# A change to a kernel

A Trainium2 kernel in Tile for eight cores. Each change is traced through the code before it is run; then its result is given, and at the end why.

## The inputs

From the reference program:

~~~python
kernel_name = 'mk_metaformer_d1_conv_nchw384_0df0a3'
~~~

The reference program's inputs, by name, type and shape, before any split over the cores:

~~~text
x: bfloat16 [8, 384, 32, 32]
L0_conv_qkv_w: bfloat16 [384, 1152]
L0_conv_qkv_b: bfloat16 [1152]
L0_conv_proj_w: bfloat16 [384, 384]
L0_conv_proj_b: bfloat16 [384]
L0_conv_mlp_w1: bfloat16 [2, 192]
L0_conv_mlp_b1: bfloat16 [192]
L0_conv_mlp_w2: bfloat16 [192, 8]
L0_conv_mlp_b2: bfloat16 [8]
L0_ffn_W1: bfloat16 [1536, 384]
L0_ffn_b1: bfloat16 [1536]
L0_ffn_W2: bfloat16 [384, 1536]
L0_ffn_b2: bfloat16 [384]
~~~

## The kernel

This version passes the check below. Lines that stand in the diff are not repeated here, as marked.

~~~python
# ... lines 1 to 18 stand in the diff
    qkv_w, qkv_b = ins["L0_conv_qkv_w"], ins["L0_conv_qkv_b"]
    proj_w, proj_b = ins["L0_conv_proj_w"], ins["L0_conv_proj_b"]
    mw1, mb1, mw2 = ins["L0_conv_mlp_w1"], ins["L0_conv_mlp_b1"], ins["L0_conv_mlp_w2"]
# ... lines 22 to 123 stand in the diff
        nc.vector.tensor_copy(gr4[:], gr[:].unsqueeze(1).broadcast_to([1, 4, 32]))
        tp2 = psM.tile([128, 512], F, name="tp2", tag="mi")
        nc.tensor.matmul(tp2[:, 0:1], lhsT=fl(gr4[:]), rhs=onesf[0:1, 0:1], start=True, stop=True)
# ... lines 127 to 288 stand in the diff
            else:
# ... lines 290 to 329 stand in the diff
~~~

## The check

Each version is built for the chip and then run in the instruction-level simulator with its race detector on. The run must end, and the outputs must be finite and agree with the reference within bounds. A version can fail by a data race, a semaphore race, a deadlock, NaN or inf, wrong values, a read of memory that it has not written, or a refusal by the build. The simulator fills memory that was never written with NaN and refuses most reads of bytes that still belong to an earlier tile. Tile gives a tile its slot at its first write; tiles of one tag take their slots in the order in which the code first writes them, while other ready work may be reordered; a deadlock over slots is found when the kernel is built.

## Change 1, to the kernel above

~~~diff
--- before.py
+++ after.py
@@ -1,18 +1,25 @@
 from contextlib import ExitStack
+import ml_dtypes
 import numpy as np
 import concourse.bass as bass
 from concourse import mybir
-from concourse.masks import make_identity
+from concourse.libnrt import PhysicalAddress, get_dma_mask_from_physical, logical_to_physical_core_id
 F = mybir.dt.float32
 B = mybir.dt.bfloat16
 ACT = mybir.ActivationFunctionType
 ALU = mybir.AluOpType
 AX = mybir.AxisListType
+ET = mybir.EngineType
 LIM = 127.99999
+SC = 48.0 ** -0.5
 def input_shard_spec():
     return {"x": (("core_a", "core_b", "hbm"), None, None, None)}
 def fl(ap):
     return ap.rearrange("p a b -> p (a b)")
+def _consts():
+    u, cc = np.meshgrid(31.0 - np.arange(63), 31.0 - np.arange(64), indexing="ij")
+    rel = np.stack([u.reshape(-1), cc.reshape(-1)]).astype(ml_dtypes.bfloat16)
+    return rel
 def kernel(tc, ins, outs):
     nc = tc.nc
     x = ins["x"]
@@ -22,102 +29,152 @@
     W1, b1, W2, b2 = ins["L0_ffn_W1"], ins["L0_ffn_b1"], ins["L0_ffn_W2"], ins["L0_ffn_b2"]
     egrid = nc.dram_tensor("egrid", [8, 4032], B)
     pidm = nc.inline_tensor(np.array([[1.0]] * 5 + [[0.0]] * 3, dtype=np.float32), "ffnmask")
+    reld = nc.inline_tensor(_consts(), "reltab")
+    idd = nc.inline_tensor(np.eye(128, dtype=np.float32), "ident")
     pid = nc.sync.partition_id()
     with tc.sbuf_pool(name="c", bufs=1) as c, tc.sbuf_pool(name="w", bufs=2) as w, \
-            tc.psum_pool(name="s", bufs=2) as psS, tc.psum_pool(name="pv", bufs=1) as psV, \
+            tc.psum_pool(name="s", bufs=2) as psS, tc.psum_pool(name="pv", bufs=2) as psV, \
             tc.psum_pool(name="mi", bufs=2) as psM, ExitStack() as st:
         early = st.enter_context(ExitStack())
         ep = early.enter_context(tc.sbuf_pool(name="early", bufs=1))
+        rel = ep.tile([2, 4032], B, name="rel")
+        nc.sync.dma_start(out=rel[:], in_=reld[:, :])
+        w1s = c.tile([2, 192], B, name="w1s")
+        nc.scalar.dma_start(out=w1s[:], in_=mw1[:, :])
+        mbb = c.tile([128, 2], B, name="mbb")
+        nc.scalar.dma_start(out=mbb[:, 0:1], in_=mb1[0:128].unsqueeze(1))
+        for e in range(2):
+            nc.scalar.dma_start(out=mbb[64 * e:64 * e + 64, 1:2], in_=mb1[128:192].unsqueeze(1))
         xt = c.tile([128, 3, 1024], B, name="xt")
-        nc.sync.dma_start(out=xt[:], in_=x[0].rearrange("(k p) h w -> p k (h w)", p=128))
-        w1s = c.tile([33, 192], B, name="w1s")
-        nc.vector.memset(w1s[:], 0.0)
-        nc.scalar.dma_start(out=w1s[0:1], in_=mw1[0:1, :])
-        nc.scalar.dma_start(out=w1s[32:33], in_=mw1[1:2, :])
-        mb1b = c.tile([96, 2], B, name="mb1b")
-        nc.scalar.dma_start(out=mb1b[:], in_=mb1[:].rearrange("(k p) -> p k", p=96))
-        mb1f = c.tile([96, 2], F, name="mb1f")
-        nc.vector.tensor_copy(mb1f[:], mb1b[:])
-        w2b = c.tile([96, 2, 8], B, name="w2b")
-        nc.scalar.dma_start(out=w2b[:], in_=mw2[:, :].rearrange("(k p) h -> p k h", p=96))
-        w2f = c.tile([96, 2, 32], F, name="w2f")
-        nc.vector.memset(w2f[:], 0.0)
-        nc.vector.tensor_copy(w2f[:, :, 0:8], w2b[:])
-        wqk = c.tile([128, 3, 2, 8, 64], B, name="wqk")
-        nc.gpsimd.memset(wqk[:], 0.0)
-        for k in range(3):
-            for t in range(2):
-                nc.sync.dma_start(
-                    out=wqk[:, k, t, :, 0:48],
-                    in_=qkv_w[k * 128:(k + 1) * 128, t * 384:(t + 1) * 384].rearrange("p (h d) -> p h d", d=48))
-        wv = c.tile([128, 3, 384], B, name="wv")
-        nc.sync.dma_start(out=wv[:], in_=qkv_w[:, 768:1152].rearrange("(k p) n -> p k n", p=128))
+        xv = x[0].rearrange("(k p) h w -> p k (h w)", p=128)
+        for n in range(2):
+            nc.sync.dma_start(out=xt[:, :, n * 512:(n + 1) * 512], in_=xv[:, :, n * 512:(n + 1) * 512])
+        idf = c.tile([128, 128], F, name="idf")
+        nc.scalar.dma_start(out=idf[:], in_=idd[:, :])
+        wraw = c.tile([128, 3, 1152], B, name="wraw")
+        wqv = qkv_w[:, :].rearrange("(k p) n -> p k n", p=128)
+        nc.sync.dma_start(out=wraw[:], in_=wqv)
+        w2b = c.tile([128, 3, 8], B, name="w2b")
+        nc.vector.memset(w2b[:], 0.0)
+        nc.scalar.dma_start(out=w2b[:, 0], in_=mw2[0:128, :])
+        nc.scalar.dma_start(out=w2b[0:64, 1], in_=mw2[128:192, :])
+        nc.scalar.dma_start(out=w2b[64:128, 2], in_=mw2[128:192, :])
         bqb = c.tile([128, 4], B, name="bqb")
         nc.vector.memset(bqb[:], 0.0)
         for hh in range(2):
             nc.scalar.dma_start(
                 out=bqb[hh * 64:hh * 64 + 48, :],
                 in_=qkv_b[0:384].rearrange("(j e d) -> e d j", e=2, d=48)[hh])
+        bv = c.tile([1, 384], B, name="bv")
+        nc.scalar.dma_start(out=bv[:], in_=qkv_b[768:1152].unsqueeze(0))
+        small = c.tile([128, 18], B, name="small")
+        nc.scalar.dma_start(out=small[:, 0:3], in_=proj_b[:].rearrange("(k p) -> p k", p=128))
+        nc.scalar.dma_start(out=small[:, 3:6], in_=b2[:].rearrange("(k p) -> p k", p=128))
+        nc.scalar.dma_start(out=small[:, 6:18], in_=b1[:].rearrange("(k p) -> p k", p=128))
+        msk = c.tile([128, 1], F, name="msk")
+        nc.sync.dma_start(out=msk[:], in_=pidm[bass.ds(pid, 1), :].broadcast_to([128, 1]))
+        w1t = c.tile([128, 3, 1536], B, name="w1t")
+        nc.sync.dma_start_transpose(out=w1t[:], in_=W1[:, :])
+        w2t = c.tile([128, 12, 384], B, name="w2t")
+        nc.sync.dma_start_transpose(out=w2t[:], in_=W2[:, :])
+        ones = c.tile([128, 128], B, name="ones")
+        nc.vector.memset(ones[:], 1.0)
+        onesf = c.tile([1, 128], F, name="onesf")
+        nc.vector.memset(onesf[:], 1.0)
+        mbf = c.tile([128, 2], F, name="mbf")
+        nc.vector.tensor_copy(mbf[:], mbb[:])
+        hidA = ep.tile([128, 4, 1008], F, name="hidA")
+        hidB = ep.tile([128, 2, 1008], F, name="hidB")
+        for n in range(4):
+            ps = psS.tile([128, 2, 512], F, name="ps", tag="s")
+            for m in range(2):
+                nc.tensor.matmul(ps[:, m, 0:504], lhsT=w1s[:, 0:128],
+                                 rhs=rel[:, n * 1008 + m * 504:n * 1008 + m * 504 + 504], start=True, stop=True)
+            nc.scalar.activation(hidA[:, n].rearrange("p (m f) -> p m f", m=2),
+                                 ps[:, :, 0:504], ACT.Gelu, bias=mbf[:, 0:1], scale=1.0 / 31.0)
+        for n in range(2):
+            ps = psS.tile([128, 2, 512], F, name="ps", tag="s")
+            for m in range(2):
+                for e in range(2):
+                    o = (2 * e + n) * 1008 + m * 504
+                    nc.tensor.matmul(ps[64 * e:64 * e + 64, m, 0:504], lhsT=w1s[:, 128:192],
+                                     rhs=rel[:, o:o + 504], start=True, stop=True, skip_group_check=True)
+            nc.scalar.activation(hidB[:, n].rearrange("p (m f) -> p m f", m=2),
+                                 ps[:, :, 0:504], ACT.Gelu, bias=mbf[:, 1:2], scale=1.0 / 31.0)
+        w2f = c.tile([128, 3, 32], F, name="w2f")
+        nc.vector.memset(w2f[:], 0.0)
+        nc.vector.tensor_copy(w2f[:, :, 0:8], w2b[:])
+        gp = [psV.tile([128, 512], F, name=f"gp{m}", tag="pv") for m in range(2)]
+        for m in range(2):
+            for kc in range(2):
+                for q in range(4):
+                    hid = hidA[:, q] if kc == 0 else hidB[:, q % 2]
+                    nc.tensor.matmul(gp[m][32 * q:32 * q + 32, 0:504], lhsT=w2f[:, 0 if kc == 0 else 1 + q // 2],
+                                     rhs=hid[:, m * 504:m * 504 + 504],
+                                     start=(kc == 0), stop=(kc == 1), skip_group_check=True)
+        nc.scalar.preload_act_table_set("natural_log_exp_and_others")
+        def ln_stats(src, n, eps, sq, tag):
+            sl = slice(n * 512, (n + 1) * 512)
+            mps = psM.tile([128, 512], F, name="mps", tag="mi")
+            vps = psM.tile([128, 512], F, name="vps", tag="mi")
+            for k in range(3):
+                nc.tensor.matmul(mps[:], lhsT=ones[:], rhs=src[:, k, sl], start=(k == 0), stop=(k == 2))
+            for k in range(3):
+                nc.tensor.matmul(vps[:], lhsT=ones[:], rhs=sq[:, k], start=(k == 0), stop=(k == 2))
+            mean = w.tile([128, 512], F, name="mean", tag="mean")
+            nc.vector.tensor_scalar(mean[:], mps[:], 1.0 / 384.0, None, op0=ALU.mult)
+            m2 = w.tile([128, 512], F, name="m2", tag="m2")
+            nc.vector.tensor_tensor(m2[:], mean[:], mean[:], op=ALU.mult)
+            var = w.tile([128, 512], F, name="var", tag="var")
+            nc.vector.scalar_tensor_tensor(var[:], in0=vps[:], scalar=1.0 / 384.0, in1=m2[:],
+                                           op0=ALU.mult, op1=ALU.subtract)
+            nc.vector.tensor_scalar(var[:], var[:], 0.0, eps, op0=ALU.max, op1=ALU.add)
+            nc.scalar.activation(var[:], var[:], ACT.Ln)
+            rs = w.tile([128, 512], B, name="rs", tag="rs")
+            nc.scalar.activation(rs[:], var[:], ACT.Exp, scale=-0.5)
+            return mean, rs
+        def ln_apply(src, dst, n, mean, rs):
+            sl = slice(n * 512, (n + 1) * 512)
+            d = w.tile([128, 3, 512], B, name="d", tag="d")
+            nc.vector.tensor_tensor(d[:], src[:, :, sl], mean[:].unsqueeze(1).broadcast_to([128, 3, 512]), op=ALU.subtract)
+            nc.vector.tensor_tensor(dst[:, :, sl], d[:], rs[:].unsqueeze(1).broadcast_to([128, 3, 512]), op=ALU.mult)
+        xn = c.tile([128, 3, 1024], B, name="xn", tag="xn")
+        sts = []
+        for n in range(2):
+            sq = w.tile([128, 3, 512], B, name="sq", tag="sq")
+            sl = slice(n * 512, (n + 1) * 512)
+            (nc.vector if n == 0 else nc.gpsimd).tensor_tensor(sq[:], xt[:, :, sl], xt[:, :, sl], op=ALU.mult)
+            sts.append(ln_stats(xt, n, 1e-6, sq, str(n)))
+        for n in range(2):
+            ln_apply(xt, xn, n, *sts[n])
+        wqk = [c.tile([128, 3, 2, 2, 64], B, name=f"wqk{j}") for j in range(4)]
+        for j in range(4):
+            nc.gpsimd.memset(wqk[j][:], 0.0)
+            for t in range(2):
+                nc.gpsimd.tensor_copy(wqk[j][:, :, t, :, 0:48],
+                                      wraw[:, :, t * 384 + j * 96:t * 384 + j * 96 + 96].rearrange("p k (e d) -> p k e d", e=2))
         bqf = c.tile([128, 4], F, name="bqf")
         nc.vector.tensor_copy(bqf[:], bqb[:])
-        bv = c.tile([1, 384], B, name="bv")
-        nc.scalar.dma_start(out=bv[:], in_=qkv_b[768:1152].unsqueeze(0))
+        smf = c.tile([128, 18], F, name="smf")
+        nc.vector.tensor_copy(smf[:], small[:])
+        pbf, b2f, b1f = smf[:, 0:3], smf[:, 3:6], smf[:, 6:18]
+        idb = c.tile([128, 128], B, name="idb")
+        nc.vector.tensor_copy(idb[:], idf[:])
+        sel = c.tile([128, 2], B, name="sel")
+        nc.vector.tensor_copy(sel[:, 0:1], idf[:, 48:49])
+        nc.vector.tensor_copy(sel[:, 1:2], idf[:, 112:113])
         wp = c.tile([128, 4, 384], B, name="wp")
         nc.gpsimd.memset(wp[:], 0.0)
         for hh in range(2):
             nc.sync.dma_start(
                 out=wp[hh * 64:hh * 64 + 48],
                 in_=proj_w[:, :].rearrange("(j e d) n -> e d j n", e=2, d=48)[hh])
-        small = c.tile([128, 18], B, name="small")
-        nc.scalar.dma_start(out=small[:, 0:3], in_=proj_b[:].rearrange("(k p) -> p k", p=128))
-        nc.scalar.dma_start(out=small[:, 3:6], in_=b2[:].rearrange("(k p) -> p k", p=128))
-        nc.scalar.dma_start(out=small[:, 6:18], in_=b1[:].rearrange("(k p) -> p k", p=128))
-        smf = c.tile([128, 18], F, name="smf")
-        nc.vector.tensor_copy(smf[:], small[:])
-        pbf, b2f, b1f = smf[:, 0:3], smf[:, 3:6], smf[:, 6:18]
-        w1t = c.tile([128, 3, 1536], B, name="w1t")
-        nc.sync.dma_start_transpose(out=w1t[:], in_=W1[:, :])
-        w2t = c.tile([128, 12, 384], B, name="w2t")
-        nc.sync.dma_start_transpose(out=w2t[:], in_=W2[:, :])
-        msk = c.tile([128, 1], F, name="msk")
-        nc.sync.dma_start(out=msk[:], in_=pidm[bass.ds(pid, 1), :].broadcast_to([128, 1]))
-        ones = c.tile([128, 128], B, name="ones")
-        nc.vector.memset(ones[:], 1.0)
-        onesf = c.tile([128, 128], F, name="onesf")
-        nc.vector.memset(onesf[:], 1.0)
-        idf = c.tile([128, 128], F, name="idf")
-        make_identity(nc, idf[:])
-        idb = c.tile([128, 128], B, name="idb")
-        nc.vector.tensor_copy(idb[:], idf[:])
-        sel = c.tile([128, 2], B, name="sel")
-        nc.vector.tensor_copy(sel[:, 0:1], idf[:, 48:49])
-        nc.vector.tensor_copy(sel[:, 1:2], idf[:, 112:113])
-        rel = ep.tile([33, 4032], B, name="rel")
-        nc.gpsimd.memset(rel[:], 0.0)
-        nc.gpsimd.iota(rel[0:1].rearrange("p (u c) -> p u c", c=64), pattern=[[-1, 63], [0, 64]], base=31,
-                       channel_multiplier=0, allow_small_or_imprecise_dtypes=True)
-        nc.gpsimd.iota(rel[32:33].rearrange("p (u c) -> p u c", c=64), pattern=[[0, 63], [-1, 64]], base=31,
-                       channel_multiplier=0, allow_small_or_imprecise_dtypes=True)
-        hid = ep.tile([96, 2, 4032], F, name="hid")
-        for kc in range(2):
-            for n in range(4):
-                ps = psS.tile([128, 2, 512], F, name="ps", tag="s")
-                for m in range(2):
-                    nc.tensor.matmul(ps[0:96, m, 0:504], lhsT=w1s[:, kc * 96:(kc + 1) * 96],
-                                     rhs=rel[:, n * 1008 + m * 504:n * 1008 + m * 504 + 504], start=True, stop=True)
-                nc.scalar.activation(hid[:, kc, n * 1008:(n + 1) * 1008].rearrange("p (m f) -> p m f", m=2),
-                                     ps[0:96, :, 0:504], ACT.Gelu, bias=mb1f[:, kc:kc + 1], scale=1.0 / 31.0)
-        gp = psV.tile([128, 2, 512], F, name="gp", tag="pv")
+        gm = c.tile([128, 2], F, name="gm")
         for m in range(2):
-            for kc in range(2):
-                for q in range(4):
-                    nc.tensor.matmul(gp[32 * q:32 * q + 32, m, 0:504], lhsT=w2f[:, kc],
-                                     rhs=hid[:, kc, q * 1008 + m * 504:q * 1008 + m * 504 + 504],
-                                     start=(kc == 0), stop=(kc == 1), skip_group_check=True)
-        gm = c.tile([128, 1], F, name="gm")
-        nc.vector.tensor_reduce(gm[:], gp[:, :, 0:504], AX.XY, ALU.max)
+            nc.vector.tensor_reduce(gm[:, m:m + 1], gp[m][:, 0:504], AX.X, ALU.max)
+        nc.vector.tensor_tensor(gm[:, 0:1], gm[:, 0:1], gm[:, 1:2], op=ALU.max)
         tp = psM.tile([128, 512], F, name="tp", tag="mi")
-        nc.tensor.transpose(tp[0:1, 0:128], gm[:], idf[:])
+        nc.tensor.transpose(tp[0:1, 0:128], gm[:, 0:1], idf[:])
         gr = c.tile([1, 32], F, name="gr")
         nc.vector.tensor_reduce(gr[:], tp[0:1, 0:128].rearrange("p (q h) -> p h q", q=4), AX.X, ALU.max)
         gr4 = c.tile([1, 4, 32], F, name="gr4")
@@ -127,162 +184,204 @@
         nbias = c.tile([128, 1], F, name="nbias")
         nc.vector.tensor_scalar(nbias[:], tp2[:, 0:1], -1.0, 66.0, op0=ALU.mult, op1=ALU.add)
         eg = c.tile([128, 2, 504], B, name="eg")
-        nc.scalar.activation(eg[:], gp[:, :, 0:504], ACT.Exp, bias=nbias[:, 0:1])
+        for m in range(2):
+            nc.scalar.activation(eg[:, m], gp[m][:, 0:504], ACT.Exp, bias=nbias[:, 0:1])
         for q in range(4):
-            nc.scalar.dma_start(out=egrid[:, q * 1008:(q + 1) * 1008], in_=fl(eg[32 * q:32 * q + 8]))
+            nc.sync.dma_start(out=egrid[:, q * 1008:(q + 1) * 1008], in_=fl(eg[32 * q:32 * q + 8]))
         early.close()
         att = st.enter_context(ExitStack())
-        esp = att.enter_context(tc.sbuf_pool(name="es", bufs=14, reuse_waits="tile"))
-        ptp = att.enter_context(tc.sbuf_pool(name="pt", bufs=6, reuse_waits="tile"))
+        ptp = att.enter_context(tc.sbuf_pool(name="pt", bufs=20, reuse_waits="tile"))
         ea = att.enter_context(tc.sbuf_pool(name="ea", bufs=1, reuse_waits="tile"))
-        E = [ea.tile([128, 60, 32], B, name=f"E{h}") for h in range(8)]
+        E = [ea.tile([128, 2, 60, 32], B, name=f"E{j}") for j in range(4)]
         for h in range(8):
             for a in range(4):
-                nc.sync.dma_start(out=E[h][32 * a:32 * a + 32],
+                nc.sync.dma_start(out=E[h // 2][32 * a:32 * a + 32, h % 2],
                                   in_=bass.AP(tensor=egrid, offset=h * 4032 + a * 64, ap=[[1, 32], [64, 60], [1, 32]]))
-        def layernorm(src, dst, eps):
-            sq = c.tile([128, 3, 1024], B, name="sq", tag="sq")
+        qT = [ea.tile([128, 1024], B, name=f"qT{j}") for j in range(4)]
+        kT = [ea.tile([128, 1024], B, name=f"kT{j}") for j in range(4)]
+        vs = [ea.tile([128, 8, 2, 64], B, name=f"vs{j}") for j in range(4)]
+        for j in range(4):
+            nc.gpsimd.memset(vs[j][:], 1.0)
+        def rev(n):
+            hi = 1023 - n * 512
+            lo = hi - 512
+            return slice(hi, lo if lo >= 0 else None, -1)
+        def q_proj(j, n):
+            ps = psM.tile([128, 512], F, name="psq", tag="mi")
             for k in range(3):
-                nc.gpsimd.tensor_tensor(sq[:, k], src[:, k], src[:, k], op=ALU.mult)
-            mps = psS.tile([128, 2, 512], F, name="mps", tag="s")
-            vps = psS.tile([128, 2, 512], F, name="vps", tag="s")
-            for n in range(2):
+                nc.tensor.matmul(ps[:], lhsT=fl(wqk[j][:, k, 0]), rhs=xn[:, k, n * 512:(n + 1) * 512],
+                                 start=(k == 0), stop=(k == 2))
+            nc.vector.tensor_scalar(qT[j][:, rev(n)], ps[:], bqf[:, j:j + 1], None, op0=ALU.add)
+        def k_proj(j, n):
+            ps = psM.tile([128, 512], F, name="psk", tag="mi")
+            for k in range(3):
+                nc.tensor.matmul(ps[:], lhsT=fl(wqk[j][:, k, 1]), rhs=xn[:, k, n * 512:(n + 1) * 512],
+                                 start=(k == 0), stop=(k == 2))
+            nc.vector.tensor_copy(kT[j][:, n * 512:(n + 1) * 512], ps[:])
+        def v_proj(j, n):
+            ps = psM.tile([128, 512], F, name="psv", tag="mi")
+            for i in range(4):
+                kt = 4 * n + i
+                o = ps[:, i * 96:(i + 1) * 96]
                 for k in range(3):
-                    nc.tensor.matmul(mps[:, n], lhsT=ones[:], rhs=src[:, k, n * 512:(n + 1) * 512],
-                                     start=(k == 0), stop=(k == 2))
-                for k in range(3):
-                    nc.tensor.matmul(vps[:, n], lhsT=ones[:], rhs=sq[:, k, n * 512:(n + 1) * 512],
-                                     start=(k == 0), stop=(k == 2))
-            mean = c.tile([128, 1024], F, name="mean", tag="mean")
-            nc.vector.tensor_scalar(mean[:], fl(mps[:]), 1.0 / 384.0, None, op0=ALU.mult)
-            m2 = c.tile([128, 1024], F, name="m2", tag="ln")
-            nc.vector.tensor_tensor(m2[:], mean[:], mean[:], op=ALU.mult)
-            var = c.tile([128, 1024], F, name="var", tag="var")
-            nc.vector.scalar_tensor_tensor(var[:], in0=fl(vps[:]), scalar=1.0 / 384.0, in1=m2[:],
-                                           op0=ALU.mult, op1=ALU.subtract)
-            epst = c.tile([128, 1], F, name="epst", tag="epst")
-            nc.vector.memset(epst[:], eps)
-            nc.vector.tensor_scalar(var[:], var[:], 0.0, None, op0=ALU.max)
-            ln = c.tile([128, 1024], F, name="ln", tag="ln")
-            nc.scalar.activation(ln[:], var[:], ACT.Ln, bias=epst[:, 0:1])
-            rs = c.tile([128, 1024], B, name="rs", tag="rs")
-            nc.scalar.activation(rs[:], ln[:], ACT.Exp, scale=-0.5)
+                    nc.tensor.matmul(o, lhsT=xn[:, k, kt * 128:(kt + 1) * 128], rhs=wraw[:, k, 768 + j * 96:864 + j * 96],
+                                     start=(k == 0), stop=False)
+                nc.tensor.matmul(o, lhsT=ones[0:1, :], rhs=bv[:, j * 96:(j + 1) * 96], start=False, stop=True)
+            nc.vector.tensor_copy(vs[j][:, 4 * n:4 * n + 4, :, 0:48],
+                                  ps[:, 0:384].rearrange("p (t e d) -> p t e d", t=4, e=2))
+        oT = [c.tile([128, 1024], B, name=f"oT{j}") for j in range(4)]
+        ous = {}
+        def norm_a(j, n, pv):
+            ou = w.tile([128, 512], B, name="ou", tag="ou")
+            nc.vector.tensor_copy(ou[:], pv[:])
+            ous[j, n] = ou
+        def norm_b(j, n):
+            ou = ous[j, n]
+            lp = psM.tile([128, 512], F, name="lp", tag="mi")
+            for q in range(4):
+                nc.tensor.matmul(lp[:, 2 * q:2 * q + 2], lhsT=ou[:, q * 128:(q + 1) * 128], rhs=sel[:],
+                                 start=True, stop=True, skip_group_check=True)
+            lr = w.tile([128, 8], F, name="lr", tag="lr")
+            nc.vector.reciprocal(lr[:], lp[:, 0:8])
+            lb = w.tile([128, 4, 2, 64], B, name="lb", tag="lb")
+            nc.vector.tensor_copy(lb[:], lr[:].rearrange("p (q e) -> p q e", e=2).unsqueeze(3).broadcast_to([128, 4, 2, 64]))
+            ous[j, n] = (ou, lb)
+        def norm_c(j, n):
+            ou, lb = ous.pop((j, n))
+            rb = psM.tile([128, 512], F, name="rb", tag="mi")
+            for q in range(4):
+                nc.tensor.matmul(rb[:, q * 128:(q + 1) * 128], lhsT=fl(lb[:, q]), rhs=idb[:],
+                                 start=True, stop=True, skip_group_check=True)
+            nc.vector.tensor_tensor(oT[j][:, rev(1 - n)], rb[:], ou[:], op=ALU.mult)
+        def bin_mean1(g, nm1):
+            ps = psM.tile([128, 512], F, name="psb", tag="mi")
             for k in range(3):
-                d = w.tile([128, 1024], B, name="d")
-                nc.vector.tensor_tensor(d[:], src[:, k], mean[:], op=ALU.subtract)
-                nc.vector.tensor_tensor(dst[:, k], d[:], rs[:], op=ALU.mult)
-        xn = c.tile([128, 3, 1024], B, name="xn")
-        layernorm(xt, xn, 1e-6)
-        qT = c.tile([128, 4, 1024], B, name="qT")
-        kT = c.tile([128, 4, 1024], B, name="kT")
-        vs = c.tile([128, 8, 8, 64], B, name="vs")
-        nc.gpsimd.memset(vs[:], 1.0)
-        def qk_proj(j):
-            for t, dst in ((0, qT), (1, kT)):
-                for n in range(2):
-                    ps = psM.tile([128, 512], F, name="psq", tag="mi")
-                    for k in range(3):
-                        nc.tensor.matmul(ps[:], lhsT=wqk[:, k, t, 2 * j:2 * j + 2].rearrange("p e d -> p (e d)"),
-                                         rhs=xn[:, k, n * 512:(n + 1) * 512], start=(k == 0), stop=(k == 2))
-                    if t == 0:
-                        hi = 1023 - n * 512
-                        lo = hi - 512
-                        o = dst[:, j, hi:(lo if lo >= 0 else None):-1]
-                        nc.vector.tensor_scalar(o, ps[:], bqf[:, j:j + 1], None, op0=ALU.add)
-                    else:
-                        nc.vector.tensor_copy(dst[:, j, n * 512:(n + 1) * 512], ps[:])
-        qk_proj(0)
-        for kt in range(8):
-            ps = psM.tile([128, 512], F, name="psv", tag="mi")
-            for k in range(3):
-                nc.tensor.matmul(ps[:, 0:384], lhsT=xn[:, k, kt * 128:(kt + 1) * 128], rhs=wv[:, k],
-                                 start=(k == 0), stop=False)
-            nc.tensor.matmul(ps[:, 0:384], lhsT=ones[0:1, :], rhs=bv[:], start=False, stop=True)
-            nc.vector.tensor_copy(vs[:, kt, :, 0:48], ps[:, 0:384].rearrange("p (h d) -> p h d", d=48))
-        oT = c.tile([128, 4, 1024], B, name="oT")
-        SC = 48.0 ** -0.5
-        for j in range(4):
-            if j < 3:
-                qk_proj(j + 1)
-            pv = psV.tile([128, 2, 512], F, name="pv", tag="pv")
-            for kt in range(8):
+                nc.tensor.matmul(ps[:, 0:307], lhsT=ones[:], rhs=w1t[:, k, g * 307:(g + 1) * 307], start=(k == 0), stop=(k == 2))
+            nc.vector.tensor_reduce(nm1[:, g:g + 1], ps[:, 0:307], AX.X, ALU.add)
+        def bin_mean2(nm2):
+            ps = psM.tile([128, 512], F, name="psb", tag="mi")
+            for k in range(12):
+                nc.tensor.matmul(ps[:, 0:380], lhsT=ones[:], rhs=w2t[:, k, 0:380], start=(k == 0), stop=(k == 11))
+            nc.vector.tensor_reduce(nm2[:, 0:5], ps[:, 0:380].rearrange("p (g f) -> p g f", g=5), AX.X, ALU.add)
+        def bin_scale(nm, cnt):
+            nc.vector.tensor_scalar(nm[:], nm[:], 1.0 / cnt, None, op0=ALU.mult)
+        def bin_apply(wt, g, gs, nm):
+            v = wt[:, :, g * gs:(g + 1) * gs]
+            nc.vector.tensor_scalar(v, v, nm[:, g:g + 1], 1e30, op0=ALU.subtract, op1=ALU.mult)
+            nc.vector.tensor_scalar(v, v, 1.0, -1.0, op0=ALU.min, op1=ALU.max)
+        nm1 = c.tile([128, 5], F, name="nm1")
+        nm2 = c.tile([128, 5], F, name="nm2")
+        t = c.tile([128, 3, 1024], B, name="t")
+        tn = c.tile([128, 3, 1024], B, name="tn", tag="xn")
+        def proj(n, m):
+            ps = psM.tile([128, 512], F, name="psp", tag="mi")
+            sl = slice(n * 512, (n + 1) * 512)
+            for j in range(4):
+                nc.tensor.matmul(ps[:], lhsT=wp[:, j, m * 128:(m + 1) * 128], rhs=oT[j][:, sl],
+                                 start=(j == 0), stop=(j == 3))
+            nc.vector.scalar_tensor_tensor(t[:, m, sl], in0=ps[:], scalar=pbf[:, m:m + 1], in1=xt[:, m, sl],
+                                           op0=ALU.add, op1=ALU.add)
+        l2 = {}
+        def ln2_sq(n):
+            sq = w.tile([128, 3, 512], B, name="sq", tag="sq")
+            sl = slice(n * 512, (n + 1) * 512)
+            nc.vector.tensor_tensor(sq[:], t[:, :, sl], t[:, :, sl], op=ALU.mult)
+            l2[n] = sq
+        def ln2_stats(n):
+            l2[n] = ln_stats(t, n, 1e-5, l2[n], "t")
+        def ln2_apply(n):
+            ln_apply(t, tn, n, *l2[n])
+        units = [(j, n, kt) for j in range(4) for n in range(2) for kt in range(8)]
+        N = len(units)
+        fill = {}
+        def at(step, f, *a):
+            fill.setdefault(step, []).append((f, a))
+        for j in range(1, 4):
+            b0 = 16 * (j - 1)
+            for i, (f, n) in enumerate(((q_proj, 0), (k_proj, 0), (k_proj, 1), (q_proj, 1), (v_proj, 0), (v_proj, 1))):
+                at(b0 + (5 if j == 1 else 3) + 2 * i, f, j, n)
+        for g in range(5):
+            at(17 + 2 * g, bin_mean1, g, nm1)
+        at(27, bin_scale, nm1, 307.0 * 384.0)
+        at(28, bin_mean2, nm2)
+        at(29, bin_scale, nm2, 76.0 * 1536.0)
+        for g in range(5):
+            at(34 + 2 * g, bin_apply, w1t, g, 307, nm1)
+            at(35 + 2 * g, bin_apply, w2t, g, 76, nm2)
+        with tc.manual_schedule(engines={ET.PE, ET.Activation, ET.DVE, ET.Pool}):
+            nc.vector.memset(w1t[:, :, 1535:1536], 0.0)
+            nc.vector.memset(w2t[:, :, 380:384], 0.0)
+            k_proj(0, 0)
+            q_proj(0, 0)
+            k_proj(0, 1)
+            q_proj(0, 1)
+            v_proj(0, 0)
+            v_proj(0, 1)
+            stile, ptile, pvt = {}, {}, {}
+            def qk(i):
+                j, n, kt = units[i]
+                s = psS.tile([128, 2, 512], F, name="s", tag="s")
+                qo = 512 * (1 - n)
                 for hh in range(2):
-                    h = 2 * j + hh
-                    r = slice(hh * 64, hh * 64 + 64)
-                    s = psS.tile([128, 2, 512], F, name="s", tag="s")
-                    for n in range(2):
-                        nc.tensor.matmul(s[:, n], lhsT=kT[r, j, kt * 128:(kt + 1) * 128],
-                                         rhs=qT[r, j, n * 512:(n + 1) * 512], start=True, stop=True)
-                    e = esp.tile([128, 1024], B, name="e")
-                    nc.scalar.activation(e[:], fl(s[:]), ACT.Exp, scale=SC)
-                    p = ptp.tile([128, 1024], B, name="p")
-                    eng = nc.gpsimd if (kt == 3) else nc.vector
-                    eng.tensor_tensor(p[:], e[:], fl(E[h][:, 4 * kt:4 * kt + 32]), op=ALU.mult)
-                    for n in range(2):
-                        nc.tensor.matmul(pv[r, n], lhsT=vs[:, kt, h], rhs=p[:, n * 512:(n + 1) * 512],
-                                         start=(kt == 0), stop=(kt == 7), skip_group_check=True)
-            ou = w.tile([128, 1024], B, name="ou")
-            nc.vector.tensor_copy(ou[:], fl(pv[:]))
-            lp = psM.tile([128, 512], F, name="lp", tag="mi")
-            for qt in range(8):
-                nc.tensor.matmul(lp[:, 2 * qt:2 * qt + 2], lhsT=ou[:, qt * 128:(qt + 1) * 128], rhs=sel[:],
-                                 start=True, stop=True, skip_group_check=True)
-            lr = w.tile([128, 16], F, name="lr")
-            nc.vector.reciprocal(lr[:], lp[:, 0:16])
-            lb = w.tile([128, 8, 2, 64], B, name="lb")
-            nc.vector.tensor_copy(lb[:], lr[:].rearrange("p (q e) -> p q e", e=2).unsqueeze(3).broadcast_to([128, 8, 2, 64]))
-            for n in range(2):
-                rb = psM.tile([128, 512], F, name="rb", tag="mi")
-                for q in range(4):
-                    nc.tensor.matmul(rb[:, q * 128:(q + 1) * 128],
-                                     lhsT=lb[:, 4 * n + q].rearrange("p e d -> p (e d)"), rhs=idb[:],
-                                     start=True, stop=True, skip_group_check=True)
-                hi = 1023 - n * 512
-                lo = hi - 512
-                nc.vector.tensor_tensor(oT[:, j, hi:(lo if lo >= 0 else None):-1], rb[:], ou[:, n * 512:(n + 1) * 512], op=ALU.mult)
+                    r = slice(64 * hh, 64 * hh + 64)
+                    nc.tensor.matmul(s[:, hh], lhsT=kT[j][r, kt * 128:(kt + 1) * 128], rhs=qT[j][r, qo:qo + 512],
+                                     start=True, stop=True)
+                stile[i] = s
+            def soft(i):
+                j, n, kt = units[i]
+                p = ptp.tile([128, 2, 512], B, name="p")
+                nc.scalar.activation(p[:], stile.pop(i)[:], ACT.Exp, scale=SC)
+                ro = 4 * kt + 16 * (1 - n)
+                ew = E[j][:, :, ro:ro + 16].rearrange("p e a b -> p e (a b)")
+                (nc.gpsimd if i % 4 == 1 else nc.vector).tensor_tensor(p[:], p[:], ew, op=ALU.mult)
+                ptile[i] = p
+            def pvm(i):
+                j, n, kt = units[i]
+                if kt == 0:
+                    pvt[j, n] = psV.tile([128, 512], F, name="pv", tag="pv")
+                pv = pvt[j, n]
+                p = ptile.pop(i)
+                for hh in range(2):
+                    nc.tensor.matmul(pv[64 * hh:64 * hh + 64, :], lhsT=vs[j][:, kt, hh], rhs=p[:, hh],
+                                     start=(kt == 0), stop=(kt == 7), skip_group_check=True)
+            LAG = 6
+            qk(0)
+            for i in range(N + LAG + 8):
+                if i + 1 < N:
+                    qk(i + 1)
+                if i < N:
+                    soft(i)
+                if LAG <= i < N + LAG:
+                    pvm(i - LAG)
+                    j, n, kt = units[i - LAG]
+                    if kt == 7:
+                        norm_a(j, n, pvt.pop((j, n)))
+                        at(i + 1, norm_b, j, n)
+                        at(i + 2, norm_c, j, n)
+                        if j == 3:
+                            for m in range(3):
+                                at(i + 3 + m, proj, n, m)
+                            at(i + 5, ln2_sq, n)
+                            at(i + 6, ln2_stats, n)
+                            at(i + 7, ln2_apply, n)
+                for f, a in fill.pop(i, []):
+                    f(*a)
+            for i in sorted(fill):
+                for f, a in fill[i]:
+                    f(*a)
         att.close()
         lt = st.enter_context(tc.sbuf_pool(name="late", bufs=1, reuse_waits="tile"))
-        def binarize(wt, nk, gs, ncol, tag):
-            wb = wt
-            sums = c.tile([128, 8], F, name="sums" + tag)
-            for g in range(5):
-                nc.vector.tensor_reduce(sums[:, g:g + 1], wt[:, :, g * gs:(g + 1) * gs], AX.XY, ALU.add)
-            mp = psM.tile([128, 512], F, name="mp", tag="mi")
-            nc.tensor.matmul(mp[:, 0:5], lhsT=onesf[:], rhs=sums[:, 0:5], start=True, stop=True)
-            mean = c.tile([128, 8], F, name="wm" + tag)
-            nc.vector.tensor_scalar(mean[:, 0:5], mp[:, 0:5], 1.0 / (gs * nk * 128), None, op0=ALU.mult)
-            nc.gpsimd.memset(wb[:, :, 5 * gs:ncol], 0.0)
-            for g in range(5):
-                sl = slice(g * gs, (g + 1) * gs)
-                nc.gpsimd.tensor_scalar(wb[:, :, sl], wt[:, :, sl], mean[:, g:g + 1], 1e30, op0=ALU.subtract, op1=ALU.mult)
-                nc.gpsimd.tensor_scalar(wb[:, :, sl], wb[:, :, sl], 1.0, -1.0, op0=ALU.min, op1=ALU.max)
-            return wb
-        w1b = binarize(w1t, 3, 307, 1536, "1")
-        w2bn = binarize(w2t, 12, 76, 384, "2")
-        t = c.tile([128, 3, 1024], B, name="t")
-        for n in range(2):
-            for m in range(3):
-                ps = psM.tile([128, 512], F, name="psp", tag="mi")
-                for j in range(4):
-                    nc.tensor.matmul(ps[:], lhsT=wp[:, j, m * 128:(m + 1) * 128], rhs=oT[:, j, n * 512:(n + 1) * 512],
-                                     start=(j == 0), stop=(j == 3))
-                sl = slice(n * 512, (n + 1) * 512)
-                nc.vector.scalar_tensor_tensor(t[:, m, sl], in0=ps[:], scalar=pbf[:, m:m + 1], in1=xt[:, m, sl],
-                                               op0=ALU.add, op1=ALU.add)
-        tn = c.tile([128, 3, 1024], B, name="tn", tag="xn")
-        layernorm(t, tn, 1e-5)
-        def gscale(mx, nm, mult, tag):
+        def gscale(mx, mult, tag):
             mx1 = c.tile([128, 1], F, name="mx1" + tag)
-            nc.vector.tensor_reduce(mx1[:], mx[:, 0:nm], AX.X, ALU.max)
+            nc.vector.tensor_reduce(mx1[:], mx[:], AX.X, ALU.max)
             tp = psM.tile([128, 512], F, name="tpg", tag="mi")
             nc.tensor.transpose(tp[0:1, 0:128], mx1[:], idf[:])
             g = c.tile([1, 4], F, name="g" + tag)
             nc.vector.tensor_reduce(g[:, 0:1], tp[0:1, 0:128], AX.X, ALU.max)
-            nc.vector.tensor_scalar(g[:, 1:2], g[:, 0:1], 1e-5, None, op0=ALU.add)
+            nc.vector.tensor_scalar(g[:, 1:2], g[:, 0:1], 1e-5, 1.0 / 128.0, op0=ALU.add, op1=ALU.mult)
             nc.vector.reciprocal(g[:, 2:3], g[:, 1:2])
-            nc.vector.tensor_scalar(g[:, 3:4], g[:, 2:3], 128.0, None, op0=ALU.mult)
             gb = psM.tile([128, 512], F, name="gb", tag="mi")
-            nc.tensor.matmul(gb[:, 0:1], lhsT=onesf[0:1, :], rhs=g[:, 3:4], start=True, stop=True)
+            nc.tensor.matmul(gb[:, 0:1], lhsT=onesf[0:1, :], rhs=g[:, 2:3], start=True, stop=True)
             s = c.tile([128, 1], F, name="s" + tag)
             if mult is None:
                 nc.vector.tensor_copy(s[:], gb[:, 0:1])
@@ -290,40 +389,61 @@
                 nc.vector.tensor_tensor(s[:], gb[:, 0:1], mult[:], op=ALU.mult)
             return s
         y = lt.tile([128, 12, 1024], B, name="y")
-        mx = c.tile([128, 12], F, name="mx")
-        for m in range(12):
-            ps = psS.tile([128, 2, 512], F, name="psf", tag="s")
-            for n in range(2):
+        mx = c.tile([128, 24], F, name="mx")
+        for n in range(2):
+            sl = slice(n * 512, (n + 1) * 512)
+            for m in range(12):
+                pool, tag = ((psS, "s"), (psV, "pv"), (psM, "mi"))[m % 3]
+                ps = pool.tile([128, 512], F, name="psf", tag=tag)
                 for k in range(3):
-                    nc.tensor.matmul(ps[:, n], lhsT=w1b[:, k, m * 128:(m + 1) * 128], rhs=tn[:, k, n * 512:(n + 1) * 512],
+                    nc.tensor.matmul(ps[:], lhsT=w1t[:, k, m * 128:(m + 1) * 128], rhs=tn[:, k, sl],
                                      start=(k == 0), stop=(k == 2))
-            nc.scalar.activation(y[:, m], fl(ps[:]), ACT.Identity, bias=b1f[:, m:m + 1])
-            nc.vector.tensor_reduce(mx[:, m:m + 1], y[:, m], AX.X, ALU.max, apply_absolute_value=True)
-        s1 = gscale(mx, 12, None, "1")
-        acc = [psS.tile([128, 2, 512], F, name="acc0", tag="s"), psS.tile([128, 2, 512], F, name="acc1", tag="s"),
-               psV.tile([128, 2, 512], F, name="acc2", tag="pv")]
+                nc.scalar.activation(y[:, m, sl], ps[:], ACT.Identity, bias=b1f[:, m:m + 1])
+                nc.vector.tensor_reduce(mx[:, 12 * n + m:12 * n + m + 1], y[:, m, sl], AX.X, ALU.max, apply_absolute_value=True)
+        s1 = gscale(mx, None, "1")
+        acc = [psS.tile([128, 2, 512], F, name="acc0", tag="s"), psS.tile([128, 2, 512], F, name="acc1", tag="s")]
+        av = [psV.tile([128, 512], F, name="av0", tag="pv"), psV.tile([128, 512], F, name="av1", tag="pv")]
+        def accs(o, n):
+            return acc[o][:, n] if o < 2 else av[n][:]
         for m in range(12):
             nc.scalar.activation(y[:, m], y[:, m], ACT.Gelu, scale=s1[:, 0:1])
             nc.vector.tensor_scalar(y[:, m], y[:, m], LIM, None, op0=ALU.min)
             for o in range(3):
                 for n in range(2):
-                    nc.tensor.matmul(acc[o][:, n], lhsT=w2bn[:, m, o * 128:(o + 1) * 128], rhs=y[:, m, n * 512:(n + 1) * 512],
+                    nc.tensor.matmul(accs(o, n), lhsT=w2t[:, m, o * 128:(o + 1) * 128], rhs=y[:, m, n * 512:(n + 1) * 512],
                                      start=(m == 0), stop=(m == 11))
         z = lt.tile([128, 3, 1024], F, name="z")
-        mz = c.tile([128, 3], F, name="mz")
+        mz = c.tile([128, 6], F, name="mz")
         for o in range(3):
-            nc.scalar.activation(z[:, o], fl(acc[o][:]), ACT.Identity, bias=b2f[:, o:o + 1])
-            nc.vector.tensor_reduce(mz[:, o:o + 1], z[:, o], AX.X, ALU.max, apply_absolute_value=True)
-        s2 = gscale(mz, 3, msk, "2")
-        ob = c.tile([128, 3, 1024], B, name="ob", tag="sq")
+            for n in range(2):
+                sl = slice(n * 512, (n + 1) * 512)
+                nc.scalar.activation(z[:, o, sl], accs(o, n), ACT.Identity, bias=b2f[:, o:o + 1])
+                nc.vector.tensor_reduce(mz[:, 2 * o + n:2 * o + n + 1], z[:, o, sl], AX.X, ALU.max, apply_absolute_value=True)
+        s2 = gscale(mz, msk, "2")
+        ob = [c.tile([128, 1024], B, name=f"ob{o}") for o in range(3)]
         for o in range(3):
             nc.vector.tensor_scalar(z[:, o], z[:, o], s2[:, 0:1], LIM, op0=ALU.mult, op1=ALU.min)
-            nc.vector.scalar_tensor_tensor(ob[:, o], in0=z[:, o], scalar=-LIM, in1=t[:, o], op0=ALU.max, op1=ALU.add)
-        every = lt.tile([128, 8, 3072], B, name="every")
-        with tc.collective(replica_groups=[list(range(8))], shared_outs=[every[:]], sems=1) as cc:
-            (recv,) = cc.sems
-            cc.remote_dma_broadcast_einops(every[:], fl(ob[:]), remote_sem=recv, repeat="R p f -> S p R f")
-            cc.wait_inc(recv, 16, acquire=[every[:]])
-        for r in range(8):
-            nc.sync.dma_start(out=outs[0][r].rearrange("(k p) h w -> p k (h w)", p=128),
-                              in_=every[:, r].rearrange("p (k f) -> p k f", k=3))
+            nc.vector.scalar_tensor_tensor(ob[o][:], in0=z[:, o], scalar=-LIM, in1=t[:, o], op0=ALU.max, op1=ALU.add)
+        ev = [lt.tile([128, 8, 1024], B, name=f"ev{o}") for o in range(3)]
+        with tc.collective(replica_groups=[list(range(8))], shared_outs=[e[:] for e in ev], sems=3) as cc:
+            for arm in tc.SwitchCoreId([ET.Pool], n=512):
+                r = arm.logical % 8
+                dst = logical_to_physical_core_id(arm.logical - r, arm.node_id_4, trn_type="TRN2")
+                pa = PhysicalAddress.from_phys(dst)
+                mask = get_dma_mask_from_physical(arm.pa.phys, dst)
+                total = 0
+                for q in range(8):
+                    pq = logical_to_physical_core_id(arm.logical - r + q, arm.node_id_4, trn_type="TRN2")
+                    total += bin(get_dma_mask_from_physical(pq, dst)).count("1")
+                for o in range(3):
+                    cc.remote_dma(ev[o][:, r], ob[o][:], remote_sem=cc.sems[o], pid=pa.pnc, routing_id=pa.rid,
+                                  dma_engine_mask=mask)
+                if r == 0:
+                    for o in range(3):
+                        cc.wait_inc(cc.sems[o], total, acquire=[ev[o][:]])
+        for k in tc.Switch({ET.SP: pid}, 8):
+            if k == 0:
+                for o in range(3):
+                    for r in range(0, 8, 4):
+                        nc.sync.dma_start(out=outs[0][r:r + 4, o * 128:(o + 1) * 128].rearrange("r p h w -> p r (h w)"),
+                                          in_=ev[o][:, r:r + 4])
~~~

### Trace

1. The hunks in order.
- Header: `make_identity` is dropped; `ml_dtypes` and the physical-address helpers are imported; `_consts()` makes a bf16 table [2,4032].
- Setup: `rel` and `idf` come by DMA; pool `pv` goes to `bufs=2`; `hid` is split into `hidA`/`hidB`; `gp` becomes two one-bank tiles; `wraw` replaces `wqk`/`wv` loads; layernorm works in halves.
- Middle: `E`, `qT`, `kT`, `vs`, `oT` become per-pair tiles; 64 units run under `tc.manual_schedule` with `LAG = 6` and a `fill` table; binarize moves there.
- Tail: per-half FFN, three `ob`/`ev`, sends to one leader, output written from one core.

2. PSUM. `s`: 2 slots of [128,2,512] fp32, 4 banks. `pv`: 2 slots of one bank. `mi`: 2 of one. 4+2+2 = 8, exactly the eight banks. The later `psf` [128,512] in tag `s` is smaller than the slot. It fits.

3. SBUF in bytes. `c`: 384+6144+512+6912+768+18432+256+512+384+6144+6144+256+3072+512+128+2016+8192+6144+6144 = 73056, plus about 900 of small tiles. `w`: 2×(3×2048+1024+2×3072+1024+32+1024) = 30784. `pt` 20×2048 = 40960; `ea` 30720+3×8192 = 55296. Total about 201000 against about 212,800. Early (32256) and late (24576+12288+49152 = 86016) are smaller than the attention phase's 96256. Room remains.

4. The position MLP. `u` is 31 down to -31, `cc` 31 down to -32, order "ij", so index u*64+c matches the old iota; integers this small are exact in bf16. `w1s` and `rel` both span partitions 0:2. `mbb` column 0 gets 128 rows, column 1 gets two 64-row copies, so all is written before `mbf`. Does `hidB` meet the right weights? For (n,e), `o = (2 * e + n) * 1008` puts q=2e+n on partitions 64e. The reader takes `hidB[:, q % 2]` with `w2f[:, 1 + q // 2]`; plane 1 has rows 0:64 and plane 2 rows 64:128, the rest memset to zero. q=3: e=1, n=1, plane 2. Correct, and the zero half multiplies written finite values.

5. The two `e` matmuls write different quadrants of one bank, and `gp` likewise by q. The Trainium skill's PSUM page states `first_mm` clears per bank × quadrant, so the starts do not disturb one another. The maximum is joined through `gm[:, 0:1]`, then `gr4` and `tp2` read as before; `onesf[0:1, 0:1]` exists in the [1,128] tile.

6. Layernorm. Both `mean` and `rs` tiles live in `sts` before the applies: two calls, `bufs=2`. `sq` likewise. `mps` and `vps` fill both `mi` slots, and their readers need no further `mi` tile. `vps` is the one PSUM operand of its instruction. No slot cycle.

7. Weights. `wqk[j][:, :, t, :, 0:48]` is [128,3,2,48], matching the rearranged 96 columns at t*384+j*96; columns 48:64 stay zero. `fl(wqk[j][:, k, 0])` is [128,128]. V takes 768+j*96 to 864+j*96. The bias rows sit at hh*64. All hold.

8. `v_proj` opens four groups in one bank, each with start at k==0. Does group i=1 wipe group 0? The start clears bits and not data, group 0 has had its stop matmul, and matmuls complete in order. Nothing more is added to group 0, so its sums stay.

9. Fill timing. j=1: steps 5,7,9,11 (q0,k0,k1,q1), 13,15 (v). `qk(16)` issues at i=15 and reads kT[1] and qT[1] columns 512:1024, written by `q_proj(1,0)` via `rev(0)` at 5. `pvm(16)` is at i=22. j=2 ends at 29 with `qk(32)` at 31; j=3 ends at 45 with `qk(48)` at 47. Every write precedes its read in code order.

10. Index map. n=0: qo=512, so E rows begin at ro = 4kt+16; n=1: ro = 4kt. The largest slice is 44:60 of 60. The output goes to `rev(1 - n)`; n=0 gives columns 511 down to 0, which `proj(0, m)` reads as 0:512. Consistent with reversed q.

11. Slots in the loop. i=0: `qk(1)` takes the second `s` slot, `soft(0)` frees the first; i=1: `qk(2)` waits for that exp, which waits only for `qk(0)`. Mid, i=29: `p` has at most about 7 live of 20. `pv`: `norm_a` frees each at kt==7. Last: i=69 gives unit (3,1,7); norms at 70 and 71, proj 72–74, `ln2_sq` at 74 after proj m=2, stats 75, apply 76, below 78. `tn` shares tag `xn`; its first write is at 61+7 = 68, after the last `xn` reader at 45. The four engines' code order is topological, so no cycle appears.

12. Row tiles. `qk` now uses row tiles 0 and 64 in one pair. The Trainium skill's PSUM page warns that different row tiles may not access one bank together. `s[:, hh]` gives each row tile its own 2 KiB bank. Closed.

13. Binarize. Sums by ones-matmuls give means over 307*384 and 76*1536, equal to the old gs*nk*128. `bin_mean1` ends at 25, scale at 27, applies from 34; `nm2` is ready at 29. Tail columns 1535 and 380:384 are memset outside the mean slices. In-place DVE `tensor_scalar` with identical pattern is legal.

14. FFN. `mx` column 12n+m fills all 24, `mz` 2o+n all 6. `(g+1e-5)/128` inverted equals 128/(g+1e-5). `acc` takes both `s` slots and `av` both `pv`, after `s1` has followed every `psf`. Right.

15. Exchange. Each core sends `ob[o]` to `ev[o][:, r]` on the core with r=0. Can the leader's wait pass early? `total` sums the mask popcounts of all eight sources; each sem belongs to one `o`, so only the full sum passes. The old broadcast's 16 fits two engines per source. How a masked send counts is not printed. `shared_outs` names all three `ev`, and `acquire` precedes the read.

16. Output. `for k in tc.Switch({ET.SP: pid}, 8)` stores only for k==0. ev is [128,4,1024] per store and channel o*128+p matches `ob[o]`. Cores 1 to 7 read no unwritten `ev`, but leave their `outs` unwritten, where the old code stored on every core. Whether outputs of other cores are compared is not in the printed lines; no line there makes it fail.

17. Weighing. Shapes, slots, order and space close. The riskiest new access is the leader's read of `ev`, closed by `cc.wait_inc(cc.sems[o], total, acquire=[ev[o][:]])`. Remaining doubt lies in the leader-only store and the builder's mask counting. The forecast is a pass.

Verdict before the run: it passes the check (chance of passing: 70 in 100).

### Result

The version passed the check.

## Why change 1 passed

A near version read memory that it had not written, or went out of bounds:

~~~text
concourse.bass_interp.WorkerFailure: Worker process crashed during simulation: 1 (exit code 1), 2 (exit code 1), 3 (exit code 1), 4 (exit code 1), 5 (exit code 1), 6 (exit code 1), 7 (exit code 1), 8 (exit code 1)
Worker 1 raised RuntimeError: Attempt to read data for sbuf tensor oT3_367 (id: 71) accessed memory that's uninitialized
(The other workers' errors are in this exception's `raised`, and on stderr.)
~~~

From that version to this one:

~~~diff
--- before.py
+++ after.py
@@ -253,5 +253,5 @@
                 nc.tensor.matmul(rb[:, q * 128:(q + 1) * 128], lhsT=fl(lb[:, q]), rhs=idb[:],
                                  start=True, stop=True, skip_group_check=True)
-            nc.vector.tensor_tensor(oT[j][:, rev(n)], rb[:], ou[:], op=ALU.mult)
+            nc.vector.tensor_tensor(oT[j][:, rev(1 - n)], rb[:], ou[:], op=ALU.mult)
         def bin_mean1(g, nm1):
             ps = psM.tile([128, 512], F, name="psb", tag="mi")
@@ -442,6 +442,8 @@
                     for o in range(3):
                         cc.wait_inc(cc.sems[o], total, acquire=[ev[o][:]])
-        for o in range(3):
-            for r in range(0, 8, 4):
-                nc.sync.dma_start(out=outs[0][r:r + 4, o * 128:(o + 1) * 128].rearrange("r p h w -> p r (h w)"),
-                                  in_=ev[o][:, r:r + 4])
+        for k in tc.Switch({ET.SP: pid}, 8):
+            if k == 0:
+                for o in range(3):
+                    for r in range(0, 8, 4):
+                        nc.sync.dma_start(out=outs[0][r:r + 4, o * 128:(o + 1) * 128].rearrange("r p h w -> p r (h w)"),
+                                          in_=ev[o][:, r:r + 4])
~~~

What the message reports is a fault in the column map of `oT`. `q_proj` stores tokens reversed: `qT[j][:, rev(n)]` puts tokens 0 to 511 in columns 1023 down to 512. For n=0, `qk` takes `qo = 512 * (1 - n)` = 512, so `pv` column c holds token 511-c. `rev(1 - n)` is `rev(1)`, columns 511 down to 0, so each token lands at its own index.

The near version's `rev(n)` puts that half in columns 1023 to 512. Unit (3,0,7) is number 55, so its `pvm` is at i=61, `norm_c` at 63 and `proj(0, 0)` at 64. That projection reads `oT[j][:, sl]` with columns 0:512 for every j. `oT[0]` to `oT[2]` have both halves by then (the last `norm_c` for j=2 is at 55), but `oT[3]` gets its other half only at 71. The message names `oT3`, which fits exactly this early read; the reading instruction is not printed, but only `proj` reads `oT`, and `proj(0, 0)` is its first call. Those bytes would also hold the wrong tokens if written first (not run).

The second hunk of the diff mends a different fault, which the message does not report. Every send goes to the core with r = 0, so only that core's `ev` is filled, while the near version stored from `ev` on every core. A count announced in one arm is padded in the other arms at the join, so on cores 1 to 7 the announced wait does not stand for data that arrived. The guard `if k == 0` keeps those cores from reading `ev` (a version with only this fault was not run).

The rule comes from the code and the message: a half must be written, at its token columns, before the projection of that half is issued.

On a chip. No chip run of this version is shown, and a pass in the simulator leaves that open.

The trace in hindsight. The forecast was right. Step 10 decided it: it follows `qo`, `ro` and `rev(1 - n)` to columns 511 down to 0 and matches them with the read of 0:512. Step 11 gives the n=1 timing (norms at 70 and 71, proj 72 to 74), but step 17 names the `ev` read as riskiest, not `oT`. The fill steps, the slot counts and the SBUF sum of 73056 for `c` recompute. Steps 15 and 16 left open how a masked send counts and whether outputs on cores 1 to 7 are compared; the pass shows that neither makes this check fail. Step 16's remark that cores 1 to 7 read no unwritten `ev` is the point of the diff's second hunk.

To carry over. When a reversed half is produced and consumed early in a manual schedule, follow one column from the write through the index reversal to the read, and check that the same half is written before its first consumer is issued.
